# Softmax-attention phase: small index copies and variance-plus-epsilon adds move from the Pool engine to the Vector engine

A Trainium2 kernel in raw Bass, reviewed for correctness before it was run.

## The reference

~~~python
import numpy as np
import jax
import jax.numpy as jnp
def _softmax(x, axis=-1):
    return jax.nn.softmax(x, axis=axis)
def _gelu(x):
    return jax.nn.gelu(x, approximate=True)
def _silu(x):
    return jax.nn.silu(x)
def _sigmoid(x):
    return jax.nn.sigmoid(x)
def _layernorm(x, axis=-1, eps=1e-05):
    m = jnp.mean(x, axis=axis, keepdims=True)
    v = jnp.var(x, axis=axis, keepdims=True)
    return (x - m) / jnp.sqrt(v + eps)
def _scatter_add(tgt, idx, src, axis=0):
    return tgt.at[idx].add(src)
def _segment_sum(src, seg, n):
    return jax.ops.segment_sum(src, seg, n)
kernel_name = 'mk_seq_preln_d2_jaxref_r8_393f93'
def setup_inputs(seed: int=0):
    np.random.seed(seed)
    _w = jnp.asarray
    def _L0_attn_setup():
        import jax, jax.numpy as jnp
        import numpy as np
        D_MODEL = 128
        N_HEADS = 16
        HEAD_DIM = D_MODEL // N_HEADS
        N_EXPERTS = 4
        HIDDEN = 4 * D_MODEL
        B, T = (1, 256)
        def _apply_rope(x, sin, cos):
            x1, x2 = (x[..., ::2], x[..., 1::2])
            r1 = x1 * cos - x2 * sin
            r2 = x1 * sin + x2 * cos
            return jnp.stack((r1, r2), axis=-1).reshape(x.shape)
        key = jax.random.key(seed)
        ks = jax.random.split(key, 16)
        s = 0.02
        d, E, Hd = (D_MODEL, N_EXPERTS, HIDDEN)
        return {'x': jax.random.normal(ks[0], (B, T, d), dtype=jnp.float32), 'w_dw': jax.random.normal(ks[1], (d, 3), dtype=jnp.float32) * s, 'w_pw': jax.random.normal(ks[2], (d, d), dtype=jnp.float32) * s, 'w_qkv': jax.random.normal(ks[3], (3 * d, d), dtype=jnp.float32) * s, 'w_o': jax.random.normal(ks[4], (d, d), dtype=jnp.float32) * s, 'w_gate': jax.random.normal(ks[5], (d, d), dtype=jnp.float32) * s, 'b_gate': jnp.zeros((d,), dtype=jnp.float32), 'ln_g': jnp.ones((d,), dtype=jnp.float32), 'ln_b': jnp.zeros((d,), dtype=jnp.float32), 'w_moe_gate': jax.random.normal(ks[6], (E, d), dtype=jnp.float32) * s, 'w1': jax.random.normal(ks[7], (E, Hd, d), dtype=jnp.float32) * s, 'b1': jnp.zeros((E, Hd), dtype=jnp.float32), 'w2': jax.random.normal(ks[8], (E, d, Hd), dtype=jnp.float32) * s, 'b2': jnp.zeros((E, d), dtype=jnp.float32)}
    _L0_attn_in = _L0_attn_setup()
    def _L0_ffn_setup():
        import jax, jax.numpy as jnp
        import numpy as np
        D = 128
        H = 256
        E = 8
        B, T = (4, 256)
        LN_EPS = 1e-05
        key = jax.random.key(seed)
        k = jax.random.split(key, 6)
        std = 0.02
        return {'x': jax.random.normal(k[0], (B, T, D), dtype=jnp.float32), 'gate_w': jax.random.normal(k[1], (E, D), dtype=jnp.float32) * std, 'expert_w1': jax.random.normal(k[2], (E, D, H), dtype=jnp.float32) * std, 'expert_w2': jax.random.normal(k[3], (E, H, D), dtype=jnp.float32) * std, 'ln_gamma': jnp.ones((D,), dtype=jnp.float32), 'ln_beta': jnp.zeros((D,), dtype=jnp.float32)}
    _L0_ffn_in = _L0_ffn_setup()
    def _L1_attn_setup():
        import jax, jax.numpy as jnp
        import numpy as np
        import math
        DIM_EMB = 128
        DIM_QK = 128
        DIM_V = 128
        NORM_FACT = 1.0 / math.sqrt(DIM_EMB)
        key = jax.random.key(seed)
        k0, k1, k2, k3 = jax.random.split(key, 4)
        x = jax.random.normal(k0, (4, 512, DIM_EMB), dtype=jnp.float32)
        s = 1.0 / math.sqrt(DIM_EMB)
        Wq = jax.random.uniform(k1, (DIM_QK, DIM_EMB), jnp.float32, -s, s)
        Wk = jax.random.uniform(k2, (DIM_QK, DIM_EMB), jnp.float32, -s, s)
        Wv = jax.random.uniform(k3, (DIM_V, DIM_EMB), jnp.float32, -s, s)
        return {'x': x, 'Wq': Wq, 'Wk': Wk, 'Wv': Wv}
    _L1_attn_in = _L1_attn_setup()
    def _L1_ffn_setup():
        import jax, jax.numpy as jnp
        import numpy as np
        B, S, H, F, E = (4, 256, 128, 512, 8)
        key = jax.random.key(seed)
        ks = jax.random.split(key, 8)
        s = 1.0 / np.sqrt(H)
        sf = 1.0 / np.sqrt(F)
        return {'x': jax.random.normal(ks[0], (B, S, H), jnp.float32), 'wr': jax.random.uniform(ks[1], (H, E), jnp.float32, -s, s), 'br': jax.random.uniform(ks[2], (E,), jnp.float32, -s, s), 'w1': jax.random.uniform(ks[3], (E, H, F), jnp.float32, -s, s), 'b1': jax.random.uniform(ks[4], (E, F), jnp.float32, -s, s), 'w2': jax.random.uniform(ks[5], (E, F, H), jnp.float32, -sf, sf), 'b2': jax.random.uniform(ks[6], (E, H), jnp.float32, -sf, sf)}
    _L1_ffn_in = _L1_ffn_setup()
    _d = {'L0_attn_x': _L0_attn_in['x'], 'L0_attn_w_dw': _L0_attn_in['w_dw'], 'L0_attn_w_pw': _L0_attn_in['w_pw'], 'L0_attn_w_qkv': _L0_attn_in['w_qkv'], 'L0_attn_w_o': _L0_attn_in['w_o'], 'L0_attn_w_gate': _L0_attn_in['w_gate'], 'L0_attn_b_gate': _L0_attn_in['b_gate'], 'L0_attn_ln_g': _L0_attn_in['ln_g'], 'L0_attn_ln_b': _L0_attn_in['ln_b'], 'L0_attn_w_moe_gate': _L0_attn_in['w_moe_gate'], 'L0_attn_w1': _L0_attn_in['w1'], 'L0_attn_b1': _L0_attn_in['b1'], 'L0_attn_w2': _L0_attn_in['w2'], 'L0_attn_b2': _L0_attn_in['b2'], 'L0_ffn_gate_w': _L0_ffn_in['gate_w'], 'L0_ffn_expert_w1': _L0_ffn_in['expert_w1'], 'L0_ffn_expert_w2': _L0_ffn_in['expert_w2'], 'L0_ffn_ln_gamma': _L0_ffn_in['ln_gamma'], 'L0_ffn_ln_beta': _L0_ffn_in['ln_beta'], 'L1_attn_Wq': _L1_attn_in['Wq'], 'L1_attn_Wk': _L1_attn_in['Wk'], 'L1_attn_Wv': _L1_attn_in['Wv'], 'L1_ffn_wr': _L1_ffn_in['wr'], 'L1_ffn_br': _L1_ffn_in['br'], 'L1_ffn_w1': _L1_ffn_in['w1'], 'L1_ffn_b1': _L1_ffn_in['b1'], 'L1_ffn_w2': _L1_ffn_in['w2'], 'L1_ffn_b2': _L1_ffn_in['b2']}
    _x0 = _d['L0_attn_x']
    _d['L0_attn_x'] = jax.random.normal(jax.random.fold_in(jax.random.key(seed), 1), (16, 512, 128), dtype=_x0.dtype)
    del _x0
    return _d
def reference(L0_attn_x, L0_attn_w_dw, L0_attn_w_pw, L0_attn_w_qkv, L0_attn_w_o, L0_attn_w_gate, L0_attn_b_gate, L0_attn_ln_g, L0_attn_ln_b, L0_attn_w_moe_gate, L0_attn_w1, L0_attn_b1, L0_attn_w2, L0_attn_b2, L0_ffn_gate_w, L0_ffn_expert_w1, L0_ffn_expert_w2, L0_ffn_ln_gamma, L0_ffn_ln_beta, L1_attn_Wq, L1_attn_Wk, L1_attn_Wv, L1_ffn_wr, L1_ffn_br, L1_ffn_w1, L1_ffn_b1, L1_ffn_w2, L1_ffn_b2):
    def _L0_attn_ref(x, w_dw, w_pw, w_qkv, w_o, w_gate, b_gate, ln_g, ln_b, w_moe_gate, w1, b1, w2, b2):
        import jax, jax.numpy as jnp
        import numpy as np
        D_MODEL = 128
        N_HEADS = 16
        HEAD_DIM = D_MODEL // N_HEADS
        N_EXPERTS = 4
        HIDDEN = 4 * D_MODEL
        B, T = (1, 256)
        def _apply_rope(x, sin, cos):
            x1, x2 = (x[..., ::2], x[..., 1::2])
            r1 = x1 * cos - x2 * sin
            r2 = x1 * sin + x2 * cos
            return jnp.stack((r1, r2), axis=-1).reshape(x.shape)
        Bv, Tv, d = x.shape
        H, Dh = (N_HEADS, HEAD_DIM)
        dt = x.dtype
        xp = jnp.pad(x, ((0, 0), (2, 0), (0, 0)))
        y = xp[:, 0:Tv] * w_dw[:, 0] + xp[:, 1:Tv + 1] * w_dw[:, 1] + xp[:, 2:Tv + 2] * w_dw[:, 2]
        y = jnp.einsum('btd,ed->bte', y, w_pw)
        x = x + y
        qkv = jnp.einsum('btd,ed->bte', x, w_qkv).reshape(Bv, Tv, 3, H, Dh)
        q, k, v = (qkv[:, :, 0], qkv[:, :, 1], qkv[:, :, 2])
        inv_freq = 1.0 / 10000.0 ** (jnp.arange(0, Dh, 2, dtype=dt) / Dh)
        pos = jnp.arange(Tv, dtype=dt)
        theta = pos[:, None] * inv_freq[None, :]
        sin = jnp.sin(theta)[None, :, None, :]
        cos = jnp.cos(theta)[None, :, None, :]
        q = _apply_rope(q, sin, cos)
        k = _apply_rope(k, sin, cos)
        q_phi = jax.nn.elu(q) + 1.0
        k_phi = jax.nn.elu(k) + 1.0
        kv = k_phi[..., :, None] * v[..., None, :]
        kv_prefix = jnp.cumsum(kv, axis=1)
        k_prefix = jnp.cumsum(k_phi, axis=1)
        num = jnp.einsum('bthd,bthdm->bthm', q_phi, kv_prefix)
        denom = jnp.sum(q_phi * k_prefix, axis=-1, keepdims=True)
        attn = num / (denom + 1e-06)
        attn = attn.reshape(Bv, Tv, d)
        attn = jnp.einsum('btd,ed->bte', attn, w_o)
        delta = x - jnp.concatenate([x[:, :1], x[:, :-1]], axis=1)
        gate = jax.nn.sigmoid(jnp.einsum('btd,ed->bte', delta, w_gate) + b_gate)
        x = x + gate * attn
        mu = jnp.mean(x, axis=-1, keepdims=True)
        var = jnp.mean((x - mu) ** 2, axis=-1, keepdims=True)
        h = (x - mu) / jnp.sqrt(var + 1e-05) * ln_g + ln_b
        gw = jax.nn.softmax(jnp.einsum('btd,ed->bte', h, w_moe_gate), axis=-1)
        hid = jax.nn.silu(jnp.einsum('btd,efd->btef', h, w1) + b1)
        eo = jnp.einsum('btef,edf->bted', hid, w2) + b2
        ffn = jnp.einsum('bte,bted->btd', gw, eo)
        return x + ffn
    def _L0_ffn_ref(x, gate_w, expert_w1, expert_w2, ln_gamma, ln_beta):
        import jax, jax.numpy as jnp
        import numpy as np
        D = 128
        H = 256
        E = 8
        B, T = (4, 256)
        LN_EPS = 1e-05
        Bb, Tt, Dd = x.shape
        x_flat = x.reshape(Bb * Tt, Dd)
        gate_logits = x_flat @ gate_w.T
        gate_probs = jax.nn.softmax(gate_logits, axis=-1)
        top_val = jnp.max(gate_probs, axis=-1)
        top_idx = jnp.argmax(gate_probs, axis=-1)
        top_val = top_val / (top_val + 1e-08)
        onehot = jax.nn.one_hot(top_idx, expert_w1.shape[0], dtype=x.dtype)
        xe = jnp.einsum('ne,nd->end', onehot, x_flat)
        he = jax.nn.gelu(jnp.einsum('end,edh->enh', xe, expert_w1), approximate=False)
        ye = jnp.einsum('enh,ehd->end', he, expert_w2)
        out_flat = jnp.einsum('end,ne->nd', ye, onehot) * top_val[:, None]
        out = out_flat.reshape(Bb, Tt, Dd)
        mu = jnp.mean(out, axis=-1, keepdims=True)
        var = jnp.mean((out - mu) ** 2, axis=-1, keepdims=True)
        out = (out - mu) * jax.lax.rsqrt(var + LN_EPS) * ln_gamma + ln_beta
        return out
    def _L1_attn_ref(x, Wq, Wk, Wv):
        import jax, jax.numpy as jnp
        import numpy as np
        import math
        DIM_EMB = 128
        DIM_QK = 128
        DIM_V = 128
        NORM_FACT = 1.0 / math.sqrt(DIM_EMB)
        q = jnp.einsum('bne,de->bnd', x, Wq)
        k = jnp.einsum('bne,de->bnd', x, Wk)
        v = jnp.einsum('bne,de->bnd', x, Wv)
        logits = jnp.einsum('bnd,bmd->bnm', q, k)
        score = jax.nn.softmax(logits, axis=-1) * NORM_FACT
        att = jnp.einsum('bnm,bmv->bnv', score, v)
        return att
    def _L1_ffn_ref(x, wr, br, w1, b1, w2, b2):
        import jax, jax.numpy as jnp
        import numpy as np
        B, S, H, F, E = (4, 256, 128, 512, 8)
        scores = jnp.einsum('bsh,he->bse', x, wr) + br
        expert_id = jnp.argmax(scores, axis=-1)
        h = jnp.einsum('bsh,ehf->ebsf', x, w1) + b1[:, None, None, :]
        h = jax.nn.gelu(h, approximate=False)
        y = jnp.einsum('ebsf,efh->ebsh', h, w2) + b2[:, None, None, :]
        one_hot = jax.nn.one_hot(expert_id, E, dtype=x.dtype)
        out = jnp.einsum('ebsh,bse->bsh', y, one_hot)
        return out
    x = L0_attn_x
    x = x + _L0_attn_ref(_layernorm(x, axis=-1), L0_attn_w_dw, L0_attn_w_pw, L0_attn_w_qkv, L0_attn_w_o, L0_attn_w_gate, L0_attn_b_gate, L0_attn_ln_g, L0_attn_ln_b, L0_attn_w_moe_gate, L0_attn_w1, L0_attn_b1, L0_attn_w2, L0_attn_b2)
    x = x + _L0_ffn_ref(_layernorm(x, axis=-1), L0_ffn_gate_w, L0_ffn_expert_w1, L0_ffn_expert_w2, L0_ffn_ln_gamma, L0_ffn_ln_beta)
    x = x + _L1_attn_ref(_layernorm(x, axis=-1), L1_attn_Wq, L1_attn_Wk, L1_attn_Wv)
    x = x + _L1_ffn_ref(_layernorm(x, axis=-1), L1_ffn_wr, L1_ffn_br, L1_ffn_w1, L1_ffn_b1, L1_ffn_w2, L1_ffn_b2)
    return x
_drawn_inputs = setup_inputs
def setup_inputs(seed=0):
    import zlib
    import numpy as np
    out = dict(_drawn_inputs(seed))
    spreads = {'L0_attn_b_gate': (0.0, 0.8),
     'L0_attn_ln_g': (1.0, 0.2),
     'L0_attn_ln_b': (0.0, 0.285),
     'L0_attn_b1': (0.0, 0.1),
     'L0_attn_b2': (0.0, 0.1),
     'L0_ffn_ln_gamma': (1.0, 0.2),
     'L0_ffn_ln_beta': (0.0, 0.1)}
    factors = {'L0_attn_w_qkv': 3.123,
     'L0_attn_w_o': 2.811,
     'L0_attn_w_gate': 7.619,
     'L1_attn_Wq': 3.565,
     'L1_attn_Wk': 3.497,
     'L1_attn_Wv': 3.458,
     'L1_ffn_b1': 6.894,
     'L1_ffn_b2': 4.885}
    for name, (base, spread) in spreads.items():
        noise = np.random.default_rng([zlib.crc32(name.encode()), seed]).standard_normal(out[name].shape)
        drawn = base * np.exp(spread * noise) if base else spread * noise
        out[name] = jnp.asarray(drawn.astype(out[name].dtype))
    for name, factor in factors.items():
        out[name] = (out[name] * factor).astype(out[name].dtype)
    return out
~~~

## The kernel before

This version passed the check below.

Parts that the change does not touch are left out, as marked.

~~~python
from contextlib import ExitStack
from dataclasses import dataclass
import numpy as np
import concourse.bass as bass
from concourse import mybir
F32 = mybir.dt.float32
F32R = mybir.dt.float32r
BF16 = mybir.dt.bfloat16
I32 = mybir.dt.int32
U32 = mybir.dt.uint32
ALU = mybir.AluOpType
ACT = mybir.ActivationFunctionType
AX = mybir.AxisListType
P = 128
BATCHES = 16
SEQ = 512
CT = SEQ // P
TOKENS = BATCHES * SEQ
TILES = TOKENS // P
HEADS, HD = 16, 8
MOE = 4
MOE_CHUNKS = 512 // P
EXPERTS = 8
LN_EPS = 1e-5
ROW = (132, 260)
COL_TV = 128
COL_X, COL_ID = 128, 257
SLOT = 256
REGION = TOKENS + SLOT
NSLOT = 39
DEPTH = 8
RINGS = (2, 4)
SPARE = (NSLOT - TOKENS // SLOT) * SLOT
ROWS = EXPERTS * REGION + SPARE
NO_TOKEN = 9000.0
@dataclass
class SimpleWhere:
    index: object
    row: object
    jump: object
    passed: object
    limit: object
    back: object
WCOLS = {}
# ... lines 45 to 54 left out
NW = _columns()
CCOLS = {}
def _const_columns():
    at = 0
    for name, n in [("ident", P), ("cos", SEQ), ("sin", SEQ), ("tri", P), ("block", P),
                    ("heads", HEADS), ("before", P), ("ids", TILES), ("iota", EXPERTS),
                    ("region", EXPERTS), ("slots", NSLOT)]:
        CCOLS[name] = (at, at + n)
        at += n
    return at
NCONST = _const_columns()
def program(nc, x, xt, wsmall, consts, w1t, w2t, wr0, wr1, out):
    rows_dram = [nc.dram_tensor(f"rows{i}", (ROWS, ROW[i]), F32, kind="Internal").ap() for i in range(2)]
    gates_dram = nc.dram_tensor("gates", (MOE, TILES, P), F32, kind="Internal").ap()
    z_dram = nc.dram_tensor("z_rows", (2, SEQ), F32, kind="Internal").ap()
    den_dram = nc.dram_tensor("den_rows", (HEADS, CT, P), F32, kind="Internal").ap()
    mid_dram = nc.dram_tensor("mid", (NSLOT * SLOT, P), F32, kind="Internal").ap()
    with ExitStack() as ctx:
        def sb(name, shape, dt=F32):
            return ctx.enter_context(nc.sbuf_tensor(name, shape, dt))
        X = sb("X", [P, TILES, P])
        W = sb("W", [P, NW])
        C = sb("C", [P, NCONST])
        before = sb("before", [P, P], BF16)
        ones = sb("ones", [P, P], BF16)
        minus_half = sb("minus_half", [P, CT])
        eps = sb("eps", [P, CT])
        scratch = sb("scratch", [P, 2])
        slot_row = sb("slot_row", [P, NSLOT], I32)
        slot_expert = sb("slot_expert", [P, NSLOT], I32)
        where = SimpleWhere(index=sb("where_index", [P, TILES + CT], I32), row=sb("where_row", [P, TILES]),
                            jump=sb("where_jump", [P, EXPERTS]), passed=sb("where_passed", [P, TILES, EXPERTS]),
                            limit=sb("where_limit", [P, EXPERTS]), back=sb("where_back", [P, TILES]))
        PS = ctx.enter_context(nc.psum_tensor("PS", [P, 8, 512], F32))
        def w(name):
            a, b = WCOLS[name]
            return W[:, a:b]
        def c(name):
            a, b = CCOLS[name]
            return C[:, a:b]
        scattered = [[ctx.enter_context(nc.semaphore(f"scattered{layer}_{u}")) for u in range(RINGS[layer])] for layer in range(2)]
        stored = [[ctx.enter_context(nc.semaphore(f"stored{layer}_{u}")) for u in range(DEPTH)] for layer in range(2)]
        shared = dict(nc=nc, X=X, w=w, c=c, PS=PS, before=before, ones=ones,
                      minus_half=minus_half, eps=eps, scratch=scratch)
        slots = dict(slot_row=slot_row, slot_expert=slot_expert, where=where)
        with ExitStack() as front, ExitStack() as sems:
            H = front.enter_context(nc.sbuf_tensor("H", [P, TOKENS], F32))
            LG = front.enter_context(nc.sbuf_tensor("LG", [P, TILES * MOE], F32))
            raw1 = front.enter_context(nc.sbuf_tensor("raw1", [P, MOE * 512], F32))
            w1_in = [sems.enter_context(nc.semaphore(f"w1_in{q}")) for q in range(MOE)]
            attention_front(sems=sems, wsmall=wsmall, consts=consts, W=W, C=C, x=x, xt=xt, z_dram=z_dram, den_dram=den_dram, H=H, LG=LG, raw1=raw1, w1_in=w1_in, w1t=w1t, **shared)
            mixture(sems=sems, H=H, LG=LG, raw1=raw1, w1_in=w1_in, gates_dram=gates_dram, w2t=w2t, rows=rows_dram[0], scattered=scattered[0], **slots, **shared)
        clear_semaphores(nc)
        with ExitStack() as sems:
            routed(0, sems=sems, rows=rows_dram[0], weights=wr0, dest=mid_dram, stored=stored[0], **slots, **shared)
            softmax_attention(sems=sems, mid=mid_dram, rows=rows_dram[1], scattered=scattered[1], **slots, **shared)
            routed(1, sems=sems, rows=rows_dram[1], weights=wr1, dest=out, stored=stored[1], **slots, **shared)
def clear_semaphores(nc):
# ... lines 113 to 122 left out
def attention_front(nc, sems, X, w, c, PS, before, ones, minus_half, eps, scratch, H, LG, raw1, w1_in, w1t, wsmall, consts, W, C, x, xt, z_dram, den_dram):
    with ExitStack() as ctx:
        def sb(name, shape, dt=F32):
            return ctx.enter_context(nc.sbuf_tensor(name, shape, dt))
        def sem(name):
            return sems.enter_context(nc.semaphore("a_" + name))
# ... lines 129 to 195 left out
        COPIES = 16 * 8
# ... lines 197 to 200 left out
        XT = X[:, :, :].rearrange("p t d -> p (t d)")
# ... lines 202 to 224 left out
        def _(sp):
            def load(b):
                after_previous(sp, x_in, b, 16)
                src = x[bass.ds(b, 1), :, :].rearrange("o (c p) d -> p (o c) d", p=P)
                sp.dma_start(columns(H, b).rearrange("p (c d) -> p c d", c=CT), src).then_inc(x_in, 16)
                sp.dma_start(columns(XT, b), xt[:, bass.ds(b * SEQ, SEQ)]).then_inc(xt_in, 16)
            def stack(b, u, between):
                for which, (src, dst, signal) in enumerate([(qphi, qr, q_stacked), (kphi, kr, k_stacked)]):
# ... lines 233 to 241 left out
            AHEAD = {1: ([2], [3]), 2: ([4], [5]), 3: ([6], [7]), 4: ([8], [9]), 5: ([10], [])}
# ... lines 243 to 259 left out
        def _(pool):
# ... lines 261 to 266 left out
            def inverse_deviation(b, stats_ready, mean_var, sums, done, result, ready, offset, offset_ready, used, below, per=1):
                pool.wait_ge(stats_ready, b + 1)
                after_previous(pool, used, b, per)
                nc.gpsimd.tensor_tensor(below[:, :], mean_var[:, :, 0], minus_one[:, :], ALU.mult)
                nc.gpsimd.tensor_tensor(sums[:, :], mean_var[:, :, 1], eps[:, 0:CT], ALU.add).then_inc(done, 1)
                pool.wait_ge(done, b + 1)
                nc.gpsimd.tensor_tensor(result, sums[:, :], minus_half[:, :], ALU.pow).then_inc(ready, 1)
# ... lines 274 to 503 left out
        def _(act):
# ... lines 505 to 535 left out
            def spread_scale2_in(b):
                act.wait_ge(scale2_out, 16 * b + 16)
                after_previous(act, z_ready, b)
                act.dma_start(sb2[:, :, :], z_dram.unsqueeze(0).to_broadcast([P, 2, SEQ])).then_inc(sb2_in, 16)
            def normalise_last():
                act.wait_ge(shift2_ready, BATCHES)
# ... lines 542 to 652 left out
        def _(dve):
            nc.vector.memset(ones[:, :], 1.0)
            nc.vector.memset(minus_half[:, :], -0.5)
            nc.vector.memset(scratch[:, 1:2], 0.0)
            nc.vector.memset(eps[:, :], LN_EPS).then_inc(made, 1)
            def stats(b):
                dve.wait_ge(x_in, 16 * b + 16)
# ... lines 660 to 693 left out
            def mask_scores(b, t):
                for j in range(3):
# ... lines 696 to 700 left out
                    nc.vector.tensor_tensor(am[:, j, :].rearrange("p (g q) -> p g q", g=4),
                                            PS[:, 1 + j, :].rearrange("p (g q) -> p g q", g=4),
                                            c("tri").unsqueeze(1).to_broadcast([P, 4, P]), ALU.mult).then_inc(am_ready, 1)
            def divide(b):
                dve.wait_ge(am_used, 16 * b + 16)
# ... lines 706 to 791 left out
def mixture(nc, sems, X, w, c, PS, before, ones, minus_half, eps, scratch, H, LG, raw1, w1_in, gates_dram, w2t, rows, slot_row, slot_expert, where, scattered):
    with ExitStack() as ctx:
        def sb(name, shape, dt=F32):
            return ctx.enter_context(nc.sbuf_tensor("m_" + name, shape, dt))
        def sem(name):
            return sems.enter_context(nc.semaphore("m_" + name))
        FF = MOE * 512
        raw2 = sb("raw2", [P, FF])
        w1h, w1l, w2h, w2l = (sb(n, [P, FF], F32R) for n in ("w1h", "w1l", "w2h", "w2l"))
        HH = sb("HH", [P, 2, SEQ], F32R)
        HL = sb("HL", [P, 2, SEQ], F32R)
# ... lines 803 to 809 left out
        S = sb("S", [P, 3, SEQ])
# ... lines 811 to 824 left out
        N = MOE * MOE_CHUNKS
        routing = Routing(0, ctx, nc, sems, X, w, c, PS, before, ones, minus_half, eps, scratch, rows, slot_row, slot_expert, where,
                          bank=5, scattered=scattered, x_ready=x_ready)
        ROUNDED = ()
        XT = X[:, :, :].rearrange("p t d -> p (t d)")
# ... lines 830 to 867 left out
        def _(sp):
# ... lines 869 to 873 left out
            def one(b, v, p, r, tp, tr):
                if b is not None:
# ... lines 876 to 879 left out
                    src = gates_dram[:, bass.ds(b * CT, CT), :].rearrange("e t p -> e (t p)").unsqueeze(0)
                    sp.dma_start(gb[v][:, :, :], src.to_broadcast([P, MOE, SEQ])).then_inc(gb_in[v], 16)
            over_batches(sp, one)
            routing.sp_padding(sp)
        @block.gpsimd
        def _(pool):
            routing.pool_begin(pool)
            def sums(b, e, v):
                acc = oe[:, total_of(v), :]
                if e == 1:
                    pool.wait_ge(oe_ready, MOE * b + 1)
                    nc.gpsimd.tensor_tensor(carrier[:, :], minus_half[:, :], minus_half[:, :], ALU.mult).then_inc(carried, 1)
                    nc.gpsimd.tensor_tensor(acc, acc, XT[:, bass.ds(b * SEQ, SEQ)], ALU.add).then_inc(with_x, 1)
                    pool.wait_ge(with_x, b + 1)
                pool.wait_ge(oe_ready, MOE * b + e + 1)
# ... lines 895 to 908 left out
        def _(pe):
            first = lambda b: isinstance(b, int) and b == 0
            def up(b, v, n):
                if n == 0:
                    pe.wait_ge(parts, 2 * b + 2)
                if first(b) and n % MOE_CHUNKS == 0:
                    pe.wait_ge(w_split, 2 * (n // MOE_CHUNKS) + 1)
# ... lines 916 to 1015 left out
        def _(dve):
            def split_first(b, v):
                rows = H[:, bass.ds(b * SEQ, SEQ)]
                nc.vector.tensor_copy(HH[:, v, :], rows).then_inc(parts, 1)
            def split_second(b, v):
                rows = H[:, bass.ds(b * SEQ, SEQ)]
                dve.wait_ge(parts, 2 * b + 1)
                nc.vector.tensor_tensor(HL[:, v, :], rows, HH[:, v, :].bitcast(F32), ALU.subtract).then_inc(parts, 1)
            def low(raw, hi, lo, q, done):
                dve.wait_ge(w_high, done + 1)
# ... lines 1026 to 1095 left out
class Routing:
    def __init__(self, layer, ctx, nc, sems, X, w, c, PS, before, ones, minus_half, eps, scratch, rows, slot_row, slot_expert, where,
# ... lines 1098 to 1106 left out
        def sb(name, shape, dt=F32):
            return ctx.enter_context(nc.sbuf_tensor(f"r{layer}_" + name, shape, dt))
        def sem(name):
            return sems.enter_context(nc.semaphore(f"r{layer}_" + name))
# ... lines 1111 to 1168 left out
    def dve_begin(self, dve):
        nc = self.nc
        nc.vector.tensor_copy(self.base[:, :], self.c("region")).then_inc(self.place_step, 1)
        if not self.layer:
            nc.vector.memset(self.where.index[:, :], 0)
        nc.vector.memset(self.row[:, :, :, P:ROW[self.layer]], 0.0).then_inc(self.place_step, 1)
        dve.wait_ge(self.place_step, 2)
    def dve_statistics(self, dve, b, u, turn):
# ... lines 1177 to 1182 left out
        for t in range(CT):
            ins = nc.vector.bn_aggr(self.mv[:, t, :], self.st[:, t, :])
        ins.then_inc(self.ln_stats, 1)
    def dve_normalise(self, dve, b, u, turn):
        nc = self.nc
# ... lines 1188 to 1239 left out
    def dve_gate(self, dve, b, u, turn):
# ... lines 1241 to 1251 left out
        dve.wait_ge(self.gate_step, 4 * b + 4)
        nc.vector.reciprocal(self.row[:, u, :, COL_TV:COL_TV + 1], small[:, 1, :].unsqueeze(2)).then_inc(self.tv_ready, 1)
    def dve_place(self, dve, b, u, turn):
        nc, place, base = self.nc, self.place, self.base
# ... lines 1256 to 1269 left out
    def dve_end(self, dve):
# ... lines 1271 to 1276 left out
        nc.vector.tensor_tensor(self.over[:, :, :], self.got[:, :].unsqueeze(2).to_broadcast(by_expert),
                                self.slot_at[:, :].unsqueeze(1).to_broadcast(by_expert), ALU.is_gt).then_inc(table, 1)
        dve.wait_ge(table, 3)
        nc.vector.tensor_reduce(self.tiles[:, :], self.over[:, :, :], AX.X, ALU.add).then_inc(table, 1)
# ... lines 1281 to 1287 left out
        nc.vector.tensor_tensor(self.passed[:, :, :], self.c("slots").unsqueeze(2).to_broadcast(by_slot),
                                self.ends[:, :].unsqueeze(1).to_broadcast(by_slot), ALU.is_ge).then_inc(table, 1)
        dve.wait_ge(table, 7)
        nc.vector.tensor_reduce(self.number[:, :], self.passed[:, :, :], AX.X, ALU.add).then_inc(table, 1)
# ... lines 1292 to 1300 left out
    def pool_begin(self, pool):
        nc = self.nc
        nc.gpsimd.memset(self.padding[:, :, :], 0.0).then_inc(self.ve_done, 1)
        pool.wait_ge(self.ve_done, 1)
        if self.layer:
            nc.gpsimd.memset(self.padding[:, :, COL_ID:COL_ID + 1], NO_TOKEN).then_inc(self.cleared, 1)
# ... lines 1307 to 1309 left out
    def pool_inverse_deviation(self, pool, b, u, turn):
        nc = self.nc
        pool.wait_ge(self.ln_stats, b + 1)
        nc.gpsimd.tensor_tensor(self.ve[:, :], self.mv[:, :, 1], self.eps[:, 0:CT], ALU.add).then_inc(self.ve_done, 1)
        pool.wait_ge(self.ve_done, b + 2)
        if self.layer:
            after_previous(pool, self.xn_ready, b)
        nc.gpsimd.tensor_tensor(self.rstd[:, :], self.ve[:, :], self.minus_half[:, :], ALU.pow).then_inc(self.rstd_ready, 1)
    def pool_scatter(self, pool, b, u, turn):
# ... lines 1319 to 1324 left out
        after_previous(pool, self.told_done, b)
        nc.gpsimd.tensor_tensor(self.told[:, :], self.minus_half[:, :], self.minus_half[:, :], ALU.mult).then_inc(self.told_done, 1)
        for t in range(CT):
            nc.gpsimd.indirect_dma_start(
                out=self.rows, out_offset=bass.IndirectOffsetOnAxis(ap=self.posi[:, u, t:t + 1], axis=0),
                in_=self.row[:, u, t, :], in_offset=None).then_inc(self.scattered[u], 16)
    def pool_end(self, pool):
        for u in range(self.buffers):
            pool.wait_ge(self.scattered[u], 16 * TILES // self.buffers)
        pool.wait_ge(self.told_done, BATCHES)
    def act_normalise(self, act, b, u, turn):
        nc = self.nc
# ... lines 1337 to 1388 left out
    def act_copy_x(self, act, b, u, turn):
        nc = self.nc
        nc.scalar.activation(self.row[:, u, :, COL_X:COL_X + P], self.X[:, bass.ds(b * CT, CT), :], ACT.Copy).then_inc(self.x_copied, 1)
    def sp_padding(self, sp):
        sp.wait_ge(self.cleared, 1)
# ... lines 1394 to 1406 left out
def routed(layer, nc, sems, X, w, c, PS, before, ones, minus_half, eps, scratch, rows, weights, dest, slot_row, slot_expert, where, stored):
# ... lines 1408 to 1410 left out
    with ExitStack() as ctx:
        def sb(name, shape, dt=F32):
            return ctx.enter_context(nc.sbuf_tensor(f"f{layer}_" + name, shape, dt))
        def sem(name):
            return sems.enter_context(nc.semaphore(f"f{layer}_" + name))
# ... lines 1416 to 1453 left out
        TURNS = -(-NSLOT // DEPTH)
        LAST = (NSLOT - 1) % DEPTH
# ... lines 1456 to 1460 left out
        def _(sp):
            def load(s, u):
# ... lines 1463 to 1466 left out
                if since(s, DEPTH):
                    sp.wait_ge(res_ready, s - (DEPTH - 1))
                sp.dma_start(row[:, u, :, :], rows[bass.ds(r, SLOT), :].rearrange("(p a) r -> p a r", a=2)).then_inc(rows_in[u], 16)
                if with_weights:
                    sp.dma_start(wt[:, u, :], weights[bass.ds(e, 1), :, :].rearrange("o p n -> (o p) n")).then_inc(weights_in[u], 16)
            def store_pair(s, u):
                sp.wait_ge(res_ready, s + 2)
# ... lines 1474 to 1490 left out
        def _(pool):
            def inverse_deviation(s, v):
                pool.wait_ge(mv_ready, s + 1)
                nc.gpsimd.tensor_tensor(ve[:, v, :], mv[:, v, :, 1], eps[:, 0:2], ALU.add).then_inc(ve_done, 1)
                pool.wait_ge(ve_done, s + 1)
                nc.gpsimd.tensor_tensor(rstd[:, v, :], ve[:, v, :], minus_half[:, 0:2], ALU.pow).then_inc(rstd_ready, 1)
            def store(s, u):
                pool.wait_ge(res_ready, s + 1)
                after_previous(pool, told_done, s)
                nc.gpsimd.tensor_tensor(told[:, :], minus_half[:, :], minus_half[:, :], ALU.mult).then_inc(told_done, 1)
                for a in range(2):
                    nc.gpsimd.indirect_dma_start(
# ... lines 1503 to 1562 left out
        def _(act):
            def load_weights(s, u):
                e = act.value_load(slot_expert[0:1, bass.ds(s, 1)], min_val=0, max_val=EXPERTS - 1)
                if since(s, DEPTH):
                    act.wait_ge(out_psum, s - (DEPTH - 1))
                act.dma_start(wt[:, u, :], weights[bass.ds(e, 1), :, :].rearrange("o p n -> (o p) n")).then_inc(weights_in[u], 16)
            if not layer:
                for s in range(1, DEPTH - 1, 2):
# ... lines 1571 to 1610 left out
        def _(dve):
# ... lines 1612 to 1630 left out
            def add_x(s, u, turn):
# ... lines 1632 to 1635 left out
                nc.vector.tensor_tensor(xb[:, v, :, :], row[:, u, :, COL_X:COL_X + P],
                                        wt[:, u, B2:B2 + P].unsqueeze(1).to_broadcast([P, 2, P]), ALU.add).then_inc(xb_ready, 1)
                dve.wait_ge(xb_ready, s + 1)
                dve.wait_ge(out_psum, s + 1)
                nc.vector.tensor_tensor(res[:, u, :, :], PS[:, 6 + v, 0:SLOT].rearrange("p (a d) -> p a d", a=2),
                                        xb[:, v, :, :], ALU.add).then_inc(res_ready, 1)
            def find_tokens(dve):
                by_tile = [P, TILES, EXPERTS]
                nc.vector.tensor_scalar(where.limit[:, :], c("region"), float(REGION), None, ALU.add).then_inc(found, 1)
                dve.wait_ge(found, 1)
                nc.vector.tensor_tensor(where.passed[:, :, :], where.row[:, :].unsqueeze(2).to_broadcast(by_tile),
                                        where.limit[:, :].unsqueeze(1).to_broadcast(by_tile), ALU.is_ge).then_inc(found, 1)
                dve.wait_ge(found, 2)
                nc.vector.tensor_tensor(where.passed[:, :, :], where.passed[:, :, :],
                                        where.jump[:, :].unsqueeze(1).to_broadcast(by_tile), ALU.mult).then_inc(found, 1)
                dve.wait_ge(found, 3)
                nc.vector.tensor_reduce(where.back[:, :], where.passed[:, :, :], AX.X, ALU.add).then_inc(found, 1)
                dve.wait_ge(found, 4)
                nc.vector.tensor_tensor(where.index[:, 0:TILES], where.row[:, :], where.back[:, :], ALU.subtract).then_inc(found, 1)
            def statistics(s, u):
                v = u % 2
# ... lines 1657 to 1700 left out
def softmax_attention(nc, sems, X, w, c, PS, before, ones, minus_half, eps, scratch, mid, rows, slot_row, slot_expert, where, scattered):
    with ExitStack() as ctx:
        def sb(name, shape, dt=F32):
            return ctx.enter_context(nc.sbuf_tensor("s_" + name, shape, dt))
        def sem(name):
            return sems.enter_context(nc.semaphore("s_" + name))
        qk = sb("qk", [P, P])
        st = sb("st", [P, CT, 6])
        mv_both = sb("mv", [P, 2, CT, 2])
        ve_both = sb("ve", [P, 2, CT])
        rstd_both = sb("rstd", [P, 2, CT])
        mv, rstd = mv_both[:, 0, :, :], rstd_both[:, 0, :]
        xn = sb("xn", [P, CT, P])
        xT = sb("xT", [P, 2, SEQ])
        yT = sb("yT", [P, 2, SEQ])
        v = sb("v", [P, 2, CT, P])
        G = sb("G", [P, 2, CT, P])
        where_now = sb("where_now", [P, 2, CT], I32)
        told = sb("told", [P, CT])
        nmax = sb("nmax", [P, CT])
# ... lines 1721 to 1725 left out
        fetched = [sem(f"fetched{u}") for u in range(2)]
        located = sem("located"); told_done = sem("told_done"); added = sem("added"); qk_psum = sem("qk_psum"); qk_ready = sem("qk_ready")
        ln = sem("ln"); ln_stats = sem("ln_stats"); ve_done = sem("ve_done"); rstd_ready = sem("rstd_ready")
        xn_ready = sem("xn_ready"); xT_psum = sem("xT_psum"); xT_ready = sem("xT_ready")
        y_psum = sem("y_psum"); y_ready = sem("y_ready"); v_psum = sem("v_psum"); v_ready = sem("v_ready")
# ... lines 1731 to 1734 left out
        ident = c("ident")
        routing = Routing(1, ctx, nc, sems, X, w, c, PS, before, ones, minus_half, eps, scratch, rows, slot_row, slot_expert, where,
                          bank=7, scattered=scattered, x_ready=x_ready)
        routing.mv, routing.rstd, routing.rstd_ready, routing.rstd_lag = mv_both[:, 1, :, :], rstd_both[:, 1, :], rstd_ready, 3
        OUT = (6, 1)
        LOOP = (6, 14)
        STEPS = (-3, BATCHES + 3)
        def over_steps(eng, step):
            for b in range(STEPS[0], LOOP[0]):
                step(b, b % 2, b % 4, (b - 2) // 4)
            with eng.Fori(0, (LOOP[1] - LOOP[0]) // 4) as i:
                for k in range(4):
                    step(i * 4 + (LOOP[0] + k), (LOOP[0] + k) % 2, (LOOP[0] + k) % 4, i + 1)
            for b in range(LOOP[1], STEPS[1]):
                step(b, b % 2, b % 4, (b - 2) // 4)
        def exists(b):
            return not isinstance(b, int) or 0 <= b < BATCHES
        def tile(b, t, lag):
            b, t = (b, t - lag) if t >= lag else (b + (-1), t - lag + CT)
            return (b, t) if exists(b) else None
        def not_first(b, t, n):
            return not isinstance(b, int) or CT * b + t >= n
        @block.sync
        def _(sp):
            routing.sp_padding(sp)
        @block.gpsimd
        def _(pool):
            def inverse_deviations(b):
                parts = slice(0 if exists(b + 2) else 1, 2 if exists(b + (-1)) else 1)
                shape = [P, parts.stop - parts.start, CT]
                if exists(b + 2):
                    pool.wait_ge(ln_stats, b + 3)
                    if not isinstance(b, int) or b >= -1:
                        pool.wait_ge(xn_ready, b + 2)
                if exists(b + (-1)):
                    pool.wait_ge(routing.ln_stats, b)
                    if not isinstance(b, int) or b >= 2:
                        pool.wait_ge(routing.xn_ready, b + (-1))
                nc.gpsimd.tensor_tensor(ve_both[:, parts, :], mv_both[:, parts, :, 1],
                                        eps[:, 0:CT].unsqueeze(1).to_broadcast(shape), ALU.add).then_inc(ve_done, 1)
                pool.wait_ge(ve_done, b + 3)
                nc.gpsimd.tensor_tensor(rstd_both[:, parts, :], ve_both[:, parts, :],
                                        minus_half[:, :].unsqueeze(1).to_broadcast(shape), ALU.pow).then_inc(rstd_ready, 1)
            def fetch(b, u):
                if not isinstance(b, int) or b >= 2:
                    pool.wait_ge(added, b + (-1))
                nc.gpsimd.tensor_copy(where_now[:, u, :], where.index[:, bass.ds(b * CT, CT)]).then_inc(located, 1)
                pool.wait_ge(located, b + 1)
                nc.gpsimd.tensor_tensor(told[:, :], minus_half[:, :], minus_half[:, :], ALU.mult).then_inc(told_done, 1)
                for t in range(CT):
                    nc.gpsimd.indirect_dma_start(
                        out=G[:, u, t, :], out_offset=None, in_=mid,
                        in_offset=bass.IndirectOffsetOnAxis(ap=where_now[:, u, t:t + 1], axis=0)).then_inc(fetched[u], 16)
            def step(b, u, ring, turn):
                if exists(b + 3):
                    fetch(b + 3, 1 - u)
                ending = isinstance(b, int) and b == BATCHES
                if ending:
                    inverse_deviations(b)
                if exists(b + (-3)):
                    routing.pool_scatter(pool, b + (-3), (ring - 3) % 4, None)
                if (exists(b + 2) or exists(b + (-1))) and not ending:
                    inverse_deviations(b)
            routing.pool_begin(pool)
            over_steps(pool, step)
            routing.pool_end(pool)
        @block.tensor
        def _(pe):
            nc.tensor.matmul(PS[:, 1, 0:P], w("q1"), w("k1"), start=True, stop=True).then_inc(qk_psum, 1)
            def turn_xn(b):
                pe.wait_ge(xn_ready, b + 1)
                after_previous(pe, v_ready, b)
                for t in range(CT):
                    mm = nc.tensor.transpose(PS[:, 0, t * P:(t + 1) * P], xn[:, t, :], ident)
                mm.then_inc(xT_psum, 1)
            def project(b, u):
# ... lines 1811 to 1843 left out
            def step(b, u, ring, turn):
                for t in range(CT):
                    if exists(b):
                        score(b, u, t)
                    lagging = tile(b, t, 1)
                    if lagging:
                        attend(*lagging)
                    if t == 1 and exists(b + 1):
                        turn_xn(b + 1)
                    if t == 2 and exists(b + (-2)):
                        routing.pe_turn(pe, b + (-2), (ring - 2) % 4, None)
                    if t == 3 and exists(b + (-2)):
                        routing.pe_scores(pe, b + (-2), u, None)
                    lagging = tile(b, t, 2)
                    if lagging:
                        weigh(lagging[0], u if t >= 2 else 1 - u, lagging[1])
                    if t == 0 and exists(b + (-3)):
                        routing.pe_count(pe, b + (-3), 1 - u, None)
                    if t == 2 and exists(b + 1):
                        project(b + 1, 1 - u)
                    if t == 3 and exists(b + 1):
                        values(b + 1, 1 - u)
            over_steps(pe, step)
        @block.scalar
        def _(act):
# ... lines 1869 to 1889 left out
                    act.wait_ge(out_psum, CT * b + (t - 1))
                nc.scalar.activation(probT[:, t % 2, :], PS[:, 4 + t % 2, :], ACT.Copy).then_inc(pT_ready, 1)
            def step(b, u, ring, turn):
                for t in range(CT):
                    lagging = tile(b, t, 1)
                    if lagging:
                        copy_p(*lagging)
                    if exists(b):
                        exps(b, u, t)
                    if t == 0 and exists(b + (-2)):
                        routing.act_normalise(act, b + (-2), (ring - 2) % 4, turn)
                    if t == 1 and exists(b + 1):
                        copy_x(b + 1, 1 - u)
                    if t == 2 and exists(b + (-2)):
                        routing.act_copy_xT(act, b + (-2), u, None)
                    if t == 2 and exists(b + 1):
                        copy_y(b + 1, 1 - u)
                    if t == 3 and exists(b + (-2)):
                        routing.act_copy_x(act, b + (-2), (ring - 2) % 4, None)
                    if t == 3 and exists(b + 1):
                        copy_v(b + 1, 1 - u)
            over_steps(act, step)
            routing.pad(act, range(EXPERTS // 2, EXPERTS))
        @block.vector
        def _(dve):
            dve.wait_ge(qk_psum, 1)
            nc.vector.tensor_copy(qk[:, :], PS[:, 1, 0:P]).then_inc(qk_ready, 1)
            def stats(b, u):
                dve.wait_ge(fetched[u], 8 * CT * b + 8 * CT * (2 - u))
                xb = X[:, bass.ds(b * CT, CT), :]
                nc.vector.tensor_tensor(xb, xb, G[:, u, :, :], ALU.add).then_inc(added, 1)
                wait_apart(dve, nc, added, b + 1, apart[:, 0:1])
                for t in range(CT):
                    nc.vector.bn_stats(st[:, t, :], X[:, bass.ds(b * CT + t, 1), :].rearrange("p o d -> p (o d)")).then_inc(ln, 1)
                wait_apart(dve, nc, ln, CT * b + CT, apart[:, 1:2])
                for t in range(CT):
                    ins = nc.vector.bn_aggr(mv[:, t, :], st[:, t, :])
                ins.then_inc(ln_stats, 1)
            def normalise(b):
                dve.wait_ge(rstd_ready, b + 1)
                after_previous(dve, xT_psum, b)
                for t in range(CT):
                    xt = X[:, bass.ds(b * CT + t, 1), :].rearrange("p o d -> p (o d)")
                    ins = nc.vector.tensor_scalar(xn[:, t, :], xt, mv[:, t, 0:1], rstd[:, t:t + 1],
                                                  ALU.subtract, ALU.mult)
                ins.then_inc(xn_ready, 1)
            def largest(b, t):
                dve.wait_ge(score_psum, CT * b + t + 1)
                nc.vector.tensor_reduce(nmax[:, t:t + 1], PS[:, 2 + t % 2, :], AX.X, ALU.max,
                                        negate=True).then_inc(max_ready, 1)
            def residual(b, u):
                dve.wait_ge(prob_ready, CT * b + CT)
                nc.vector.reciprocal(inverse[:, :], total[:, u, :]).then_inc(inv_done, 1)
                dve.wait_ge(inv_done, b + 1)
                dve.wait_ge(out_psum, CT * b + CT)
                for t in range(CT):
                    xt = X[:, bass.ds(b * CT + t, 1), :].rearrange("p o d -> p (o d)")
                    ins = nc.vector.scalar_tensor_tensor(xt, PS[:, OUT[u], t * P:(t + 1) * P], inverse[:, t:t + 1], xt,
                                                         ALU.mult, ALU.add)
                ins.then_inc(x_ready, 1)
            def step(b, u, ring, turn):
                for t in range(CT):
                    if exists(b):
                        largest(b, t)
                    if t == 0 and exists(b + 1):
                        normalise(b + 1)
                    if t == 0 and exists(b + (-2)):
                        routing.dve_shift(dve, b + (-2), u, None)
                    if t == 1 and exists(b + (-3)):
                        routing.dve_place(dve, b + (-3), (ring - 3) % 4, None)
                    if t == 1 and exists(b + (-1)):
                        residual(b + (-1), 1 - u)
                    if t == 2 and exists(b + 2):
                        stats(b + 2, u)
                    if t == 2 and exists(b + (-1)):
                        routing.dve_statistics(dve, b + (-1), 1 - u, None)
                    if t == 3 and exists(b + (-2)):
                        routing.dve_largest(dve, b + (-2), u, None)
                        routing.dve_pick(dve, b + (-2), u, None)
            routing.dve_begin(dve)
            over_steps(dve, step)
            routing.dve_end(dve)
def _stacked_rows():
    p = np.arange(P)
    return 32 * (p % 4) + HD * (p % 64 // 16) + 2 * (p % 16 // 4) + p // 64
def _constants():
    t = {}
    p = np.arange(P)
    nat = _stacked_rows()
    t["ident"] = np.eye(P)
    inv_freq = (np.float32(1.0) / np.power(np.float32(10000.0), np.arange(0, HD, 2, dtype=np.float32) / np.float32(HD))).astype(np.float32)
    theta = np.arange(SEQ, dtype=np.float32)[None, :] * inv_freq[(nat % HD) // 2][:, None]
    t["cos"] = np.cos(theta)
    t["sin"] = np.sin(theta) * np.where(nat % 2 == 0, 1.0, -1.0)[:, None]
    t["tri"] = p[:, None] <= p[None, :]
    t["before"] = p[:, None] < p[None, :]
    t["block"] = nat[:, None] // HD == p[None, :] // HD
    t["heads"] = nat[:, None] // HD == np.arange(HEADS)[None, :]
    t["ids"] = p[:, None] + P * np.arange(TILES)[None, :]
    t["iota"] = np.broadcast_to(np.arange(EXPERTS), (P, EXPERTS))
    t["region"] = np.broadcast_to(REGION * np.arange(EXPERTS), (P, EXPERTS))
    t["slots"] = np.broadcast_to(np.arange(NSLOT), (P, NSLOT))
    return np.concatenate([np.asarray(t[n], np.float32) for n in CCOLS], axis=1)
def _layout(i):
    qkv = i["L0_attn_w_qkv"]
    nat = _stacked_rows()
    col = lambda a: a.reshape(-1, 1)
    rows = lambda a: np.broadcast_to(a, (P, a.shape[-1]))
    t = {
        "pw": i["L0_attn_w_pw"].T, "q": qkv[:P][nat].T, "k": qkv[P:2 * P][nat].T, "v": qkv[2 * P:].T, "o": i["L0_attn_w_o"].T, "gate": i["L0_attn_w_gate"].T,
# ... lines 2000 to 2009 left out
    def experts(w1, w2, *more):
        f = w2.shape[1] // P
        return np.concatenate([w1, w2.reshape(EXPERTS, f, P, P).transpose(0, 2, 1, 3).reshape(EXPERTS, P, f * P), *more], axis=2)
    b1 = i["L1_ffn_b1"].reshape(EXPERTS, 4, P).transpose(0, 2, 1)
# ... lines 2014 to 2019 left out
def kernel(**inputs):
# ... lines 2021 to 2024 left out
    args = {n: nc.dram_tensor(n, a.shape, mybir.dt.from_np(a.dtype), kind="ExternalInput").ap() for n, a in arrays.items()}
    args["out"] = nc.dram_tensor("out", (TOKENS, P), F32, kind="ExternalOutput").ap()
# ... lines 2027 to 2030 left out
~~~

## The change

The change shortens the Pool engine's work per step in the softmax-attention phase. The copy of each batch's gather indices into `where_now`, and the addition of epsilon to the variances of both layernorms, now run on the Vector engine beside the code that frees or produces that data. Pool keeps the `pow` and the indirect gathers, and takes its inputs through `located` and `ve_done`. Indices are prepared two batches ahead, so `where.index` grows by one more batch of padding columns.

~~~diff
--- before.py
+++ after.py
@@ -81,9 +81,9 @@
         eps = sb("eps", [P, CT])
         scratch = sb("scratch", [P, 2])
         slot_row = sb("slot_row", [P, NSLOT], I32)
         slot_expert = sb("slot_expert", [P, NSLOT], I32)
-        where = SimpleWhere(index=sb("where_index", [P, TILES + CT], I32), row=sb("where_row", [P, TILES]),
+        where = SimpleWhere(index=sb("where_index", [P, TILES + 2 * CT], I32), row=sb("where_row", [P, TILES]),
                             jump=sb("where_jump", [P, EXPERTS]), passed=sb("where_passed", [P, TILES, EXPERTS]),
                             limit=sb("where_limit", [P, EXPERTS]), back=sb("where_back", [P, TILES]))
         PS = ctx.enter_context(nc.psum_tensor("PS", [P, 8, 512], F32))
         def w(name):
@@ -1762,25 +1762,21 @@
             def inverse_deviations(b):
                 parts = slice(0 if exists(b + 2) else 1, 2 if exists(b + (-1)) else 1)
                 shape = [P, parts.stop - parts.start, CT]
                 if exists(b + 2):
-                    pool.wait_ge(ln_stats, b + 3)
                     if not isinstance(b, int) or b >= -1:
                         pool.wait_ge(xn_ready, b + 2)
                 if exists(b + (-1)):
-                    pool.wait_ge(routing.ln_stats, b)
                     if not isinstance(b, int) or b >= 2:
                         pool.wait_ge(routing.xn_ready, b + (-1))
-                nc.gpsimd.tensor_tensor(ve_both[:, parts, :], mv_both[:, parts, :, 1],
-                                        eps[:, 0:CT].unsqueeze(1).to_broadcast(shape), ALU.add).then_inc(ve_done, 1)
                 pool.wait_ge(ve_done, b + 3)
                 nc.gpsimd.tensor_tensor(rstd_both[:, parts, :], ve_both[:, parts, :],
                                         minus_half[:, :].unsqueeze(1).to_broadcast(shape), ALU.pow).then_inc(rstd_ready, 1)
             def fetch(b, u):
                 if not isinstance(b, int) or b >= 2:
                     pool.wait_ge(added, b + (-1))
-                nc.gpsimd.tensor_copy(where_now[:, u, :], where.index[:, bass.ds(b * CT, CT)]).then_inc(located, 1)
                 pool.wait_ge(located, b + 1)
+                after_previous(pool, told_done, b)
                 nc.gpsimd.tensor_tensor(told[:, :], minus_half[:, :], minus_half[:, :], ALU.mult).then_inc(told_done, 1)
                 for t in range(CT):
                     nc.gpsimd.indirect_dma_start(
                         out=G[:, u, t, :], out_offset=None, in_=mid,
@@ -1913,19 +1909,31 @@
         @block.vector
         def _(dve):
             dve.wait_ge(qk_psum, 1)
             nc.vector.tensor_copy(qk[:, :], PS[:, 1, 0:P]).then_inc(qk_ready, 1)
+            def locate(b, u):
+                nc.vector.tensor_copy(where_now[:, u, :], where.index[:, bass.ds(b * CT, CT)]).then_inc(located, 1)
+            for b in range(2):
+                locate(b, b)
             def stats(b, u):
                 dve.wait_ge(fetched[u], 8 * CT * b + 8 * CT * (2 - u))
                 xb = X[:, bass.ds(b * CT, CT), :]
                 nc.vector.tensor_tensor(xb, xb, G[:, u, :, :], ALU.add).then_inc(added, 1)
+                locate(b + 2, u)
                 wait_apart(dve, nc, added, b + 1, apart[:, 0:1])
                 for t in range(CT):
                     nc.vector.bn_stats(st[:, t, :], X[:, bass.ds(b * CT + t, 1), :].rearrange("p o d -> p (o d)")).then_inc(ln, 1)
                 wait_apart(dve, nc, ln, CT * b + CT, apart[:, 1:2])
                 for t in range(CT):
                     ins = nc.vector.bn_aggr(mv[:, t, :], st[:, t, :])
                 ins.then_inc(ln_stats, 1)
+            def add_eps(b):
+                parts = slice(0 if exists(b + 2) else 1, 2 if exists(b + (-1)) else 1)
+                if exists(b + 2):
+                    dve.wait_ge(ln_stats, b + 3)
+                if exists(b + (-1)):
+                    dve.wait_ge(routing.ln_stats, b)
+                nc.vector.tensor_scalar(ve_both[:, parts, :], mv_both[:, parts, :, 1], LN_EPS, None, ALU.add).then_inc(ve_done, 1)
             def normalise(b):
                 dve.wait_ge(rstd_ready, b + 1)
                 after_previous(dve, xT_psum, b)
                 for t in range(CT):
@@ -1962,8 +1970,10 @@
                     if t == 2 and exists(b + 2):
                         stats(b + 2, u)
                     if t == 2 and exists(b + (-1)):
                         routing.dve_statistics(dve, b + (-1), 1 - u, None)
+                    if t == 2 and (exists(b + 2) or exists(b + (-1))):
+                        add_eps(b)
                     if t == 3 and exists(b + (-2)):
                         routing.dve_largest(dve, b + (-2), u, None)
                         routing.dve_pick(dve, b + (-2), u, None)
             routing.dve_begin(dve)
~~~

## The check

The check is the build for the chip, then a run in the instruction-level simulator with its race detector on. The run must end, and the outputs must be finite and agree with the reference within bounds. The ways it can end:

A. it passes
B. a data race: two accesses to the same memory (SBUF, PSUM or DRAM) that nothing orders, a PSUM bank conflict among them
C. a semaphore race: a wait that different increments can meet, or an increment or clear that is not ordered with a wait and can change what the wait sees
D. deadlock or hang: instructions wait on each other for ever, whether the build finds the cycle, the simulator stops, or the run times out
E. NaN or inf turns up in an output or on the way
F. wrong values: finite, but they differ from the reference by more than the check allows
G. a read of memory that was never written or still holds another tile's data, or an access out of bounds
H. the build refuses the kernel: no space, an operand or instruction that the hardware rules do not allow, or a check of the builder such as low-precision accumulation
I. the chip stops the program with an error

## The review, before the run

Steps run over b = -3..18. Steps 6..13 are dynamic, and there `exists` is always true.

**`where_now`, index range.** `locate(0)` and `locate(1)` run up front, then `stats(b, u)` issues `locate(b + 2, u)`. `stats` covers 0..15, so `locate` covers 0..17 and its last read is `where.index[:, 68:72]`. The tile is now `TILES + 2 * CT` = 72 wide, an exact fit. The tail was zeroed by layer 0's `memset(self.where.index[:, :], 0)`, which takes the whole tile. The dynamic `fetch(16)` still reads zero indices, as before.

**`where_now`, overwrite while in use.** `locate(b + 2, u)` overwrites the offsets of `fetch(b)`. It follows `dve.wait_ge(fetched[u], 8 * CT * b + 8 * CT * (2 - u))`. That is 64 for b = 0 and b = 1 and 128 for b = 2, so it requires all four gathers of that batch. `stats(16)` never runs, so nothing overwrites the offsets of `fetch(16)`. Parities agree, since b and b+2 share u.

**`located`.** Only the Vector engine increments it, in order 0..17. Pool waits for b+1. `locate(b)` sits right behind the add of batch b-2, which `fetch(b)` already needed through `added`, so there is no new cycle.

**`where.index` read on the Vector engine.** The writer is `find_tokens` in the previous block. Pool read it with no semaphore of its own before, so the block boundary already orders that write. The read also follows `qk_psum`.

**`told`.** Pool's own index copy used to separate successive writes of `told`. `after_previous(pool, told_done, b)` replaces it, with one increment per fetch starting at 0. This is the pattern `store` and `pool_scatter` use.

**`ve_done`.** `add_eps` and `inverse_deviations` both run for b = -2..16, 19 times. The wait `b + 3` goes from 1 to 19. Step 16 reorders only Pool's scatter, and `add_eps(16)` does not depend on that scatter.

**`ve_both`, overwritten while Pool reads it.** This place deserves the least trust, because the reader and the writer are now different engines and `add_eps` has no wait of its own for it. `pow(b-1)` is increment b+2 of `rstd_ready`. In step b, `normalise(b + 1)` waits for exactly b+2 at t = 0, before `add_eps(b)` at t = 2. This covers b = -1..14, and b = -2 is the first use.

For b = 15 and 16 there is no `normalise`. `dve_shift(b - 2)` does run at t = 0. With `rstd_lag = 3`, its wait should be (b-2)+1+3 = b+2, which is `pow(b-1)`. Its body is hidden. An activation computes func(scale·in + bias), so a shift fed to `act_normalise` must contain mean times rstd and has to wait for Pool. The suspicion closes on that reading.

**`mv_both`.** `add_eps` waits for `ln_stats` at b+3 and `routing.ln_stats` at b, the counts Pool used to wait for. The next `bn_aggr` into either half follows a wait on `rstd_ready`, hence on `pow(b)` and `ve_done`.

**`rstd_both`.** The waits on `xn_ready` and `routing.xn_ready` stay ahead of `pow`. Dropping Pool's statistics waits is safe, because `ve_done` implies them.

**Uninitialised reads.** `parts` is computed alike on both engines. It leaves out half 1 until b = 1 and half 0 from b = 14.

**Numerics and form.** The immediate `LN_EPS` equals the old memset value. Index values stay below 9984, inside the 2^24 limit the Trainium skill's VectorE page gives for exact integers. The `tensor_scalar` form matches the one in `find_tokens`, and both operands are [P, n, CT].

**Space.** The tile grows by 16 bytes per partition, which is a small risk only if a hidden phase fills SBUF.

**Deadlock.** The new Vector waits are on its own earlier instructions. Pool's waits on `located` and `ve_done` are now met by Vector work right behind what it waited for before, or, for `locate(0)` and `locate(1)`, up front.

Chances: A 87%, B 5%, C 1%, D 2%, E 0.5%, F 1%, G 1.5%, H 1.5%, I 0.5%.

Forecast: A

## The result

The version passed the check.

## An earlier try

An earlier version of this change failed with a data race:

~~~text
RaceCondition: Single-core race (core 0)
WRITE(s_told) without proper synchronization with prior op WRITE(s_told) which is Pool instruction #603, but this WRITE is only synchronized with Pool instructions through #602.
Prior Instruction I-9990 :  PL TensorTensor wait:S[s_located]>=1 out=[dt.float32@s_told_set:[[4, 128], [1, 4]]] in=[dt.float32@minus_half_set:[[4, 128], [1, 4]], dt.float32@minus_half_set:[[4, 128], [1, 4]]] op=AluOpType.mult  update:S[s_told_done]++1
Current Instruction I-10004 :  PL TensorTensor wait:S[s_located]>=2 out=[dt.float32@s_told_set:[[4, 128], [1, 4]]] in=[dt.float32@minus_half_set:[[4, 128], [1, 4]], dt.float32@minus_half_set:[[4, 128], [1, 4]]] op=AluOpType.mult  update:S[s_told_done]++1
~~~

From that version to this one:

~~~diff
--- before.py
+++ after.py
@@ -1769,18 +1769,19 @@
                     if not isinstance(b, int) or b >= 2:
                         pool.wait_ge(routing.xn_ready, b + (-1))
                 pool.wait_ge(ve_done, b + 3)
                 nc.gpsimd.tensor_tensor(rstd_both[:, parts, :], ve_both[:, parts, :],
                                         minus_half[:, :].unsqueeze(1).to_broadcast(shape), ALU.pow).then_inc(rstd_ready, 1)
             def fetch(b, u):
                 if not isinstance(b, int) or b >= 2:
                     pool.wait_ge(added, b + (-1))
                 pool.wait_ge(located, b + 1)
+                after_previous(pool, told_done, b)
                 nc.gpsimd.tensor_tensor(told[:, :], minus_half[:, :], minus_half[:, :], ALU.mult).then_inc(told_done, 1)
                 for t in range(CT):
                     nc.gpsimd.indirect_dma_start(
                         out=G[:, u, t, :], out_offset=None, in_=mid,
                         in_offset=bass.IndirectOffsetOnAxis(ap=where_now[:, u, t:t + 1], axis=0)).then_inc(fetched[u], 16)
             def step(b, u, ring, turn):
                 if exists(b + 3):
                     fetch(b + 3, 1 - u)
                 ending = isinstance(b, int) and b == BATCHES
~~~

## Which parts matter

Each of these was run through the same check:

- the change without its part at lines 1766 to 1766 (from `pool.wait_ge(ln_stats, b + 3)`) of the kernel before: passed the check
- the change without its part at lines 1770 to 1783 (from `pool.wait_ge(routing.ln_stats, b)`) of the kernel before: failed with a data race ("RaceCondition: Single-core race (core 0) / WRITE(s_where_now) without proper synchronization with prior op WRITE(s_where_now) which is Pool instruction #603, but this WRITE is only synchronized with Pool instructions through #600. / Prior Instruction I-9989 :  PL TensorCopy wait:S[r1_cleared]>=1 out=[dt.int32@s_where_now_set:[[8, 128], [1, 4]]] in=[dt.int32@where_index_set:[[72, 128], [1, 4]]]  update:S[s_located]++1")
- the change without its part at lines 1928 to 1966 (from `def normalise(b):`) of the kernel before: deadlocked ("DeadlockException: Deadlock detected! / simulate(): machine quiescent with 36 timeline(s) still parked — deadlock: /   core 0 I-10019: parked on SemWait { wait: SyncWait { sync_type: semaphore, id: 212, ant_name: Some("s_ve_done"), wait_mode: sem_ge_imm, wait_value: Some(1), wait_reg: None }, receive_overhead_ns: 35 }")

## Why

**`told`, where the earlier try failed.** Before the change, `fetch` issued Pool's own `tensor_copy` with `.then_inc(located, 1)` and then ran `pool.wait_ge(located, b + 1)`. That wait made Pool wait on an instruction of its own that came after the previous write of `told`, so it separated successive writes as a side effect.

With the copy on the Vector engine, the same wait does not cover Pool's previous write of `told`. The earlier try reports this. The two writes carry `wait:S[s_located]>=1` and `>=2`, which are `fetch(0)` and `fetch(1)` since the wait is `b + 1`. The prior write is Pool instruction #603, while the later one is "only synchronized with Pool instructions through #602".

The only difference from that version to this one is `after_previous(pool, told_done, b)`. The race is therefore pinned to the missing wait and its cure to this line.

**`where_now` with two unordered writers.** In the run that leaves out lines 1770 to 1783, Pool's index copy remains beside the new Vector copies, and Pool's epsilon add remains beside `add_eps`. `located` then has two producers and `where_now` two writers. It failed with a race on `s_where_now`. The second instruction of that pair is not printed.

In the passing version only `locate` writes the buffer. Its overwrite for batch b + 2 comes after `dve.wait_ge(fetched[u], 8 * CT * b + 8 * CT * (2 - u))`. That is 64, 64 and 128 for b = 0, 1 and 2, so all four gathers of batch b have landed before their offsets change. Calling `locate` before that wait would break the order (not run).

**`ve_done` must have a producer.** In code order, `inverse_deviations(-2)` stands after `fetch(1)` in Pool's step -2 and waits for b + 3 = 1. In the run without lines 1928 to 1966, no Vector instruction takes the place of the removed Pool add, so nothing increments the semaphore. The tool shows a `SemWait` parked on `s_ve_done` at value 1. In the passing version `add_eps` and `inverse_deviations` both run for b = -2..16, 19 times each, and the last wait is 19.

**`ve_both`, reused across engines.** `pow` in step b - 1 is increment b + 2 of `rstd_ready`. In step b, `normalise(b + 1)` waits for exactly that at t = 0, before `add_eps(b)` writes at t = 2. This covers b = -1..14. Steps 15 and 16 have no `normalise`. The likely order there is the wait in `dve_shift` with `rstd_lag` 3, whose body is left out. The pass shows that something orders these writes, but not which line. Calling `add_eps` before `normalise` would remove this order, and the Vector engine would also hang at waits such as `dve.wait_ge(ln_stats, b + 3)`, which its own `stats(b + 2)` meets only later in the same step (not run).

**The dropped statistics waits.** `add_eps` takes them over, and Pool receives them through `ve_done`. Keeping `pool.wait_ge(ln_stats, b + 3)` on Pool also passed, so that wait is harmless and not needed. Removing the `routing.ln_stats` wait was tested only together with its neighbours.

**Index range.** `stats` runs for batches 0..15, so `locate` reaches 17 and reads columns 68 to 71. `TILES + 2 * CT` is 72, and the failing run's text shows a row of 72. The old width of 68 would put that last read past the end (not run).

## On a chip

The pass does not settle timing on a chip: the Trainium skill's SBUF page says that Vector instructions in a two-port mode or with two SBUF inputs can block GpSimd work on a shared port, so the gain from moving work to the Vector engine is unmeasured. By the code, every write of `told` stores the same product of `minus_half` with itself and no reader is shown, so the race of the earlier try is a matter of ordering rather than of a value seen to go wrong.

## The review in hindsight

The forecast was right. The deciding step is "Pool's own index copy used to separate successive writes of `told`. `after_previous(pool, told_done, b)` replaces it". This is the hazard that the earlier try tripped over, and that line is the only difference between the two versions.

The count "The wait `b + 3` goes from 1 to 19" agrees with the deadlocked run, which is parked at value 1. "Dropping Pool's statistics waits is safe" is supported by the version itself, which drops both waits and passed; the run that kept the `ln_stats` wait passed as well, and keeping the `routing.ln_stats` wait was not tested alone.

The place named as least trusted, `ve_both` in steps 15 and 16, did hold. The review said openly that its argument there rested on a hidden body, and the runs do not show which line carries that order.

## What to carry to other kernels

When an instruction moves to another engine, list what the old engine's wait on that instruction also ordered. A wait on one's own later instruction can be the only thing between two earlier and later writes of an unrelated buffer, and that buffer then needs another wait that covers the earlier write, or an explicit drain. Move the producer whole: leaving the old copy in place gave a race, and leaving out the new producer gave a deadlock at the first wait.
